# A change to a kernel

A Trainium2 kernel in Tile. Each change is traced through the code before it is run; then its result is given, and at the end why.

## The inputs

From the reference program:

~~~python
kernel_name = 'mk_gnn_ffn_d4_gnn_r8_af9ec4'
~~~

The reference program's inputs, by name, type and shape:

~~~text
x: float32 [384, 512]
src: int32 [6144]
dst: int32 [6144]
L0_gnn_Wv: float32 [512, 512]
L0_gnn_bv: float32 [512]
L0_gnn_Ww: float32 [1024, 1024]
L0_gnn_bw: float32 [1024]
L0_gnn_Wa: float32 [128, 1]
L0_gnn_ba: float32 [1]
L0_gnn_gamma: float32 [512]
L0_gnn_beta: float32 [512]
L1_gnn_W0: float32 [512, 512]
L1_gnn_b0: float32 [512]
L1_gnn_W1: float32 [512, 512]
L1_gnn_b1: float32 [512]
L1_gnn_W2: float32 [512, 512]
L1_gnn_b2: float32 [512]
L1_gnn_gn_weight: float32 [512]
L1_gnn_gn_bias: float32 [512]
L1_gnn_gn_mean_scale: float32 [512]
L1_ffn_w_up: float32 [256, 512]
L1_ffn_w_down: float32 [512, 256]
L2_gnn_W: float32 [512, 512]
L2_gnn_b: float32 [512]
L2_ffn_w_gating: float32 [512, 6]
L2_ffn_gamma: float32 [512]
L2_ffn_w1: float32 [6, 512, 256]
L2_ffn_w2: float32 [6, 256, 512]
L3_gnn_W_self: float32 [512, 512]
L3_gnn_W_neigh: float32 [512, 512]
L3_gnn_bias: float32 [512]
L3_gnn_gamma: float32 [512]
L3_gnn_beta: float32 [512]
L3_ffn_gate_w: float32 [64, 512]
L3_ffn_gate_b: float32 [64]
L3_ffn_w1: float32 [64, 512, 256]
L3_ffn_w3: float32 [64, 512, 256]
L3_ffn_w2: float32 [64, 256, 512]
~~~

## The kernel

This version passes the check below. Parts that the changes do not touch are left out, as marked.

~~~python
from contextlib import ExitStack
import concourse.bass as bass
import concourse.tile as tile
from concourse import mybir
from concourse._compat import with_exitstack
from concourse.ap import dram_disjoint_views
F32 = mybir.dt.float32
F16 = mybir.dt.float16
BF16 = mybir.dt.bfloat16
I32 = mybir.dt.int32
AF = mybir.ActivationFunctionType
OP = mybir.AluOpType
AX = mybir.AxisListType
P = 128
N = 384
NT = N // P
D = 512
KC = D // P
E = 6144
EC = E // P
H0 = 8
HD0 = D // H0
# ... lines 23 to 26 left out
NEG = -1.0e30
W_BUFS = 7
MORE = 4
PLACED = 3
STATIC = 7
SINGLES = 14
HALF = P // 2
FAR = 1.0e6
AHEAD = 4
GQ_BUFS = 8
FETCH = 7
LAG = 2
FILL = D
DIRECT = 2
BLOCKS = [(r,) for r in range(STATIC)]
_twos = [(r, r + 1) for r in range(SINGLES, 64, 2)]
for _r in range(STATIC, SINGLES):
    BLOCKS += _twos[:3] + [(_r,)]
    _twos = _twos[3:]
BLOCKS += _twos
GROUPS = [[(r,) for r in c] for c in (range(4), range(4, STATIC), range(STATIC, 11), range(11, SINGLES))]
_twos = [(r, r + 1) for r in range(SINGLES, 64, 2)]
GROUPS += [_twos[i:i + 5] for i in range(0, len(_twos), 5)]
class WeightStream:
    def __init__(self, loads, slots):
        self.loads, self.slots = loads, slots
        self.tiles, self.taken = [], 0
    def load(self, n=1):
        for _ in range(n):
            self.tiles.append(self.loads[len(self.tiles)]())
    def take(self, n=1, ahead=True):
        first, self.taken = self.taken, self.taken + n
        if ahead:
            self.load(max(0, min(len(self.loads), first + self.slots) - len(self.tiles)))
# ... lines 61 to 68 stand in the diff
                self.last = getattr(self.engine, name)(*args, **kwargs)
            return self.last
        return call
@with_exitstack
def gnn_ffn_kernel(ctx: ExitStack, tc: tile.TileContext, a, out: bass.AP):
    nc = tc.nc
    V, S, G, T = nc.vector, nc.scalar, nc.gpsimd, nc.tensor
    const = ctx.enter_context(tc.tile_pool(name="const", bufs=1))
    wpool = ctx.enter_context(tc.tile_pool(name="weights", bufs=W_BUFS))
    layers = ExitStack()
    act = layers.enter_context(tc.tile_pool(name="act", bufs=2, side="right"))
    rows = layers.enter_context(tc.tile_pool(name="rows", bufs=3, side="right"))
    sm = ctx.enter_context(tc.tile_pool(name="small", bufs=3))
    dram = ctx.enter_context(tc.tile_pool(name="dram", bufs=1, space=bass.MemoryType.DRAM))
    ps = ctx.enter_context(tc.tile_pool(name="ps", bufs=3, space=bass.MemoryType.PSUM))
    pt = ctx.enter_context(tc.tile_pool(name="pt", bufs=2, space=bass.MemoryType.PSUM))
    flip = [0]
    def evacuate(dst, src):
        flip[0] ^= 1
        if flip[0]:
            V.tensor_copy(dst, src)
        else:
            S.copy(dst, src)
    x = const.tile([P, NT, D], F32, name="x")
    for t in range(NT):
        (nc.scalar if t == 1 else nc.sync).dma_start(x[:, t, :], a["x"][t * P:(t + 1) * P, :])
    srci = const.tile([P, EC], I32, name="srci")
    dsti = const.tile([P, EC], I32, name="dsti")
    nc.scalar.dma_start(dsti, a["dst"].rearrange("(p c) -> p c", c=EC))
    nc.scalar.dma_start(srci, a["src"].rearrange("(p c) -> p c", c=EC))
    def load_kn(src, k, n, queue=nc.sync):
        def load():
            w = wpool.tile([P, 4 * D], F32, name="w8")
            v = w.rearrange("p (k n) -> p k n", k=k)
            queue.dma_start(v, src.rearrange("(k p) n -> p k n", p=P))
# ... lines 104 to 107 left out
            w = wpool.tile([P, 4 * D], F32, name="w8")
# ... lines 109 to 121 left out
    def load_expert(j, r):
        def load():
            with tc.issue_after(issued[-1].ins) if issued else ExitStack():
                e = r if r < STATIC else expert_of(order[0], r)
                own = j % (W_BUFS + MORE) < W_BUFS
                w = (wpool if own else more[0]).tile([P, 2, KC, 2 * P], F32, name="w8")
                for i, n in enumerate(("L3_ffn_w1", "L3_ffn_w3")):
                    last = nc.sync.dma_start(w[:, i], a[n][bass.ds(e, 1)].rearrange("o (p k) n -> p (o k) n", p=P))
                got = [w, None]
                second.append((own, e, got))
                while len(second) > (2 if j < E3 - 1 else 0):
                    own, e, to = second.pop(0)
                    to[1] = (late if own else more)[0].tile([P, 2, D], F32, name="w4")
                    last = nc.sync.dma_start(to[1], a["L3_ffn_w2"][bass.ds(e, 1)].rearrange("o (p k) n -> p (o k) n", p=P))
# ... lines 136 to 140 left out
    stream = WeightStream(
# ... lines 142 to 155 left out
    jp = const.tile([P, P], I32, name="jp")
    G.iota(jp, pattern=[[1, P]], base=0, channel_multiplier=-1)
    ident = const.tile([P, P], F32, name="ident")
    known = V.tensor_scalar(ident, jp, 0.0, None, op0=OP.is_equal)
    identb = const.tile([P, P], BF16, name="identb")
    V.tensor_scalar(identb, jp, 0.0, None, op0=OP.is_equal)
    before = const.tile([P, P], F32, name="before")
    V.tensor_scalar(before, jp, 0.0, None, op0=OP.is_lt)
    nodes = const.tile([P, N], F32, name="nodes")
    G.iota(nodes, pattern=[[1, N]], base=0, channel_multiplier=0, allow_small_or_imprecise_dtypes=True)
    down16 = const.tile([P, 16], F32, name="down16")
    G.iota(down16, pattern=[[-1, 16]], base=16, channel_multiplier=0, allow_small_or_imprecise_dtypes=True)
    up16 = const.tile([P, 16], F32, name="up16")
    G.iota(up16, pattern=[[1, 16]], base=0, channel_multiplier=0, allow_small_or_imprecise_dtypes=True)
    first8 = const.tile([P, 8, 8], F32, name="first8")
    G.iota(first8, pattern=[[-1, 8], [1, 8]], base=0, channel_multiplier=0, allow_small_or_imprecise_dtypes=True)
    V.tensor_scalar(first8, first8, 0.0, None, op0=OP.is_lt)
    trib = const.tile([P, P], BF16, name="trib")
    V.tensor_scalar(trib, jp, 0.0, None, op0=OP.is_gt)
    slots = const.tile([P, P], F32, name="slots")
    G.iota(slots, pattern=[[1, P]], base=1, channel_multiplier=0, allow_small_or_imprecise_dtypes=True)
    lane = const.tile([P, 1], F32, name="lane")
    G.iota(lane, pattern=[[0, 1]], base=1, channel_multiplier=1, allow_small_or_imprecise_dtypes=True)
    onesb = const.tile([P, P], BF16, name="onesb")
    V.memset(onesb, 1.0)
    ones = const.tile([P, P], F32, name="ones")
    V.memset(ones, 1.0)
    first_row = const.tile([64, 64], F32, name="first_row")
    V.tensor_scalar(first_row, nodes[:64, :64], -1.0, float(STATIC), op0=OP.mult, op1=OP.add)
    V.tensor_scalar(first_row, first_row, 0.0, 1000.0, op0=OP.max, op1=OP.mult)
    first_col = const.tile([64, 1], F32, name="first_col")
    V.tensor_scalar(first_col, lane[:64, :], -1.0, float(STATIC + 1), op0=OP.mult, op1=OP.add)
    V.tensor_scalar(first_col, first_col, 0.0, 1000.0, op0=OP.max, op1=OP.mult)
    eid = const.tile([64, 1], F32, name="eid")
# ... lines 190 to 195 stand in the diff
        return rooted
    def normalized(src, dst):
        st = sm.tile([P, 6], F32, name="st")
        mv = sm.tile([P, 2], F32, name="mv")
        rs = sm.tile([P, 1], F32, name="rs")
        V.bn_stats(st, src)
        V.bn_aggr(mv, st)
        rsqrt(rs, mv[:, 1:2], bias=eps)
        if dst is None:
            return mv[:, 0:1], rs
        return V.tensor_scalar(dst, src, mv[:, 0:1], rs, op0=OP.subtract, op1=OP.mult)
    def turn(src, xT, t, kc=KC, dt=F32):
        p = pt.tile([P, kc, P], dt, name="tp")
        for k in range(kc):
            T.transpose(p[:, k, :], src[:, k * P:(k + 1) * P], ident if dt == F32 else identb)
        return S.copy(xT[:, :, t * P:(t + 1) * P], p)
    def features(name="xT", kc=KC, dt=F32, pool=act, **kw):
        return pool.tile([P, kc, N], dt, name=name, **kw)
    def rows_tile():
        return act.tile([P, NT, D], F32, name="xn")
    def project(p, xT, t, w, kc=KC, start=True, stop=True):
        for k in range(kc):
            last = T.matmul(p, lhsT=xT[:, k, t * P:(t + 1) * P], rhs=w(k), start=start and k == 0,
                            stop=stop and k == kc - 1)
        return last
    def bc(v, shape, axis):
        return v.unsqueeze(axis).to_broadcast(shape)
    xn, xT = rows_tile(), features()
    with tc.issue_after(known.ins):
        for t in range(NT):
            normed = normalized(x[:, t, :], xn[:, t, :])
            started = turn(xn[:, t, :], xT, t)
    res = xn
    graph = layers.enter_context(tc.tile_pool(name="graph", bufs=1, side="right"))
    AT = graph.tile([P, NT, N], F32, name="AT")
# ... lines 231 to 233 left out
    mats = [dram.tile([N * N, H0], F32, name=f"mat{i}") for i in range(2)]
    attention = ExitStack()
    att = attention.enter_context(tc.tile_pool(name="att", bufs=1))
    vals = att.tile([P, NT, D], F32, name="vals")
    plin = att.tile([P, NT, H0], F32, name="plin")
    with ExitStack() as s1:
# ... lines 240 to 250 left out
        behind = ExitStack()
# ... lines 252 to 256 left out
        V.scalar_tensor_tensor(kidx, srcf, float(N), dstf, op0=OP.mult, op1=OP.add)
# ... lines 258 to 261 left out
        V.tensor_scalar(wa_lin, wa, 0.01, None, op0=OP.mult)
        wa_relu = one.tile([P, 2 * HD0], F32, name="wa_relu")
        V.tensor_scalar(wa_relu, wa, 0.99, None, op0=OP.mult)
# ... lines 265 to 268 left out
        heads = [P, H0, 2 * HD0]
# ... lines 270 to 276 left out
        hot = {}
# ... lines 278 to 288 left out
                pT = pt.tile([P, NT, P], BF16, name="tp")
# ... lines 290 to 294 left out
        for t in range(NT):
            sb = ep.tile([P, EL], F32, name="gq", bufs=GQ_BUFS)
            for cs in halves:
                p = ps.tile([P, D], F32, name="mm")
                shown = project(p, xT, t, lambda k: ww[k // 2][:, k % 2, cs])
# ... lines 300 to 304 left out
        for t in range(NT):
            with tc.issue_after(shown.ins), tc.issue_after(ended.ins):
                sb = ep.tile([P, EW], F32, name="gp", bufs=5)
                pp = wpool.tile([P, 4 * D], F32, name="w8")[:, :3 * D].bitcast(BF16).rearrange(
                    "p (i n) -> p i n", i=3)
                for h, cs in enumerate(halves):
                    p = ps.tile([P, D], F32, name="mm")
                    shown = project(p, xT, t, lambda k: ww[2 + k // 2][:, k % 2, cs])
# ... lines 313 to 325 left out
        with tc.tile_pool(name="pa", bufs=1, space=bass.MemoryType.PSUM) as pa:
            pc = [pa.tile([P, N], F32, name=f"pc{t}") for t in range(NT)]
# ... lines 328 to 342 left out
            sums, counts = {}, []
            def scatter(c):
                return G.indirect_dma_start(out=mats[c % 2],
                                     out_offset=bass.IndirectOffsetOnAxis(ap=kidx[:, c:c + 1], axis=0),
                                     in_=sums.pop(c), in_offset=None)
# ... lines 348 to 352 left out
                    z = [ps.tile([P, D], F32, name="mm") for h in range(2)]
# ... lines 354 to 373 left out
            for c in range(EC):
                behind = ExitStack()
# ... lines 376 to 386 left out
                if c + 1 < EC:
                    multi[c + 1] = multiplied(c + 1)
                    marks.append(counts[-1])
                gp, gq = fetched.pop(c)
                z = multi.pop(c)
                lin = ep.tile([P, H0], F32, name="lin8")
                V.tensor_copy(lin, gq[:, EW:])
                w8 = sums[c] = ep.tile([P, H0], F32, name="w8", bufs=6)
                wide = bc(wa_relu, [P, H0, 2 * HD0], 1)
                if z is None:
                    V.tensor_add(gp, gp, gq[:, :EW])
                    g3 = gp.rearrange("p (h k) -> p h k", h=H0)
                    done = V.scalar_tensor_tensor(g3, g3, 0.0, wide, op0=OP.max, op1=OP.mult)
                else:
                    relu = ep.tile([P, EW], F32, name="relu", bufs=2)
                    g3 = relu.rearrange("p (h k) -> p h k", h=H0)
                    HH = H0 // 2
                    for h in range(2):
                        c8 = slice(h * HH, (h + 1) * HH)
                        done = V.scalar_tensor_tensor(g3[:, c8, :], z[h].rearrange("p (h k) -> p h k", h=HH), 0.0,
                                                      wide[:, c8, :], op0=OP.max, op1=OP.mult)
                for h in range(by_scalar(c)):
                    j = ep.tile([P, 2 * HD0], F32, name="junk", bufs=2)
                    summed = S.activation(j, g3[:, h, :], AF.Identity, accum_out=w8[:, h:h + 1])
                marks.append(summed)
                with tc.issue_after(done.ins):
                    while later:
                        done = later.pop(0)()
                marks.append(done)
                added.append(g3[:, by_scalar(c):, :])
                later.append(lambda c=c, lin=lin: add_linear(c, lin))
                behind.close()
                if c in (4, 12, 20, 28):
                    with tc.issue_after(summed.ins):
                        stream.load()
                        if c == 4:
# ... lines 423 to 616 stand in the diff
    with tc.issue_after(started.ins):
        nc.scalar.dma_start(cols, a["L1_gnn_cols"])
    quant = ExitStack()
    qp = quant.enter_context(tc.tile_pool(name="quant", bufs=2))
    wq = qp.tile([P, 4 * D], BF16, name="wq", bufs=1)
    def ternary():
        w = stream.take()
        p = ps2.tile([P, 2], F32, name="acc")
        T.matmul(p, lhsT=ones, rhs=wscale, start=True, stop=True)
        V.tensor_scalar(wscale, p, 1.0 / (2 * D * P), 1e-5, op0=OP.mult, op1=OP.max)
        winv = sm.tile([P, 2], F32, name="winv")
        V.reciprocal(winv, wscale)
        for i in range(4):
            c = slice(i * D, (i + 1) * D)
            r = qp.tile([P, D], F32, name="rnd")
            V.tensor_scalar(r, w[:, c], winv[:, i // 2:i // 2 + 1], 1.0, op0=OP.mult, op1=OP.min)
# ... lines 633 to 639 stand in the diff
            pw = [ps.tile([P, D], F32, name="mm") for t in range(NT)]
            for k in range(KC):
                for t in range(NT):
# ... lines 643 to 649 stand in the diff
            p = ps2.tile([P, N], F32, name="acc")
            for s in range(NT):
                T.matmul(p, lhsT=xw[:, s, f * P:(f + 1) * P], rhs=SN[:, s, :], start=s == 0, stop=s == NT - 1)
            mean = sm.tile([P, 1], F32, name="mean")
            var = sm.tile([P, 1], F32, name="var")
            S.activation(hT[:, f, :], p, AF.Relu, bias=cols[:, i, f:f + 1], accum_out=mean)
            V.tensor_scalar(mean, mean, cols[:, 5, f:f + 1], 1.0 / N, op0=OP.mult, op1=OP.mult)
            V.tensor_scalar(hT[:, f, :], hT[:, f, :], mean, None, op0=OP.subtract)
            j = qp.tile([P, N], F32, name="sq")
            S.activation(j, hT[:, f, :], AF.Square, accum_out=var)
            rsqrt(var, var, bias=eps, scale=1.0 / N)
            V.tensor_mul(var, var, cols[:, 3, f:f + 1])
            V.tensor_scalar(hT[:, f, :], hT[:, f, :], var, cols[:, 4, f:f + 1], op0=OP.mult, op1=OP.add)
# ... lines 663 to 668 stand in the diff
    upq = wq[:, :2 * D].rearrange("p (k n) -> p k n", k=KC)
    downq = wq[:, 2 * D:].rearrange("p (k n) -> p k n", k=2)
    F1 = 2 * P
    less = const.tile([P, 1], F32, name="less")
    V.memset(less, -MAGIC)
    def quantized(src, q, i):
        big = sm.tile([P, 1], F32, name="big", bufs=6)
        V.tensor_reduce(big, src, AX.X, OP.max, apply_absolute_value=True)
        V.tensor_scalar(big, big, 1e-5, None, op0=OP.max)
        scale = sm.tile([P, 1], F32, name="scale")
        V.reciprocal(scale, big)
        V.tensor_scalar(scale, scale, 127.0, None, op0=OP.mult)
        r = qp.tile(list(src.shape), F32, name="rnd")
        V.tensor_scalar(r, src, scale, MAGIC, op0=OP.mult, op1=OP.add)
        S.activation(q, r, AF.Identity, bias=less)
        V.tensor_scalar(big, big, wscale[:, i:i + 1], 1.0 / 127.0, op0=OP.mult, op1=OP.mult)
        return big
    qT, q1T = features("qT", KC, BF16, qp), features("q1T", 2, BF16, qp)
    xn = rows_tile()
    qs, scales = [], []
    for t in range(NT):
        V.tensor_add(x[:, t, :], x[:, t, :], back[t])
        normalized(x[:, t, :], xn[:, t, :])
        qs.append(qp.tile([P, D], BF16, name="q", bufs=3))
        scales.append(quantized(xn[:, t, :], qs[t], 0))
    ups = []
    for t in range(NT):
        turn(qs[t], qT, t, KC, BF16)
        ups.append(ps2.tile([P, F1], F32, name="acc"))
        project(ups[t], qT, t, lambda k: upq[:, k, :])
    for t in range(NT):
        h1 = qp.tile([P, F1], F32, name="h1")
        V.tensor_scalar(h1, ups[t], scales[t], 127.0, op0=OP.mult, op1=OP.min)
        V.tensor_scalar(h1, h1, 0.0, MAGIC, op0=OP.max, op1=OP.add)
        V.tensor_scalar(h1, h1, MAGIC, None, op0=OP.subtract)
        qs[t] = qp.tile([P, F1], BF16, name="q1", bufs=3)
        scales[t] = quantized(h1, qs[t], 1)
    xn, xT = rows_tile(), features()
    for t in range(NT):
        turn(qs[t], q1T, t, 2, BF16)
        p = ps2.tile([P, D], F32, name="acc")
# ... lines 710 to 716 left out
    scaled = ExitStack()
# ... lines 718 to 723 left out
        p = ps.tile([P, D], F32, name="mm")
# ... lines 725 to 727 left out
    with tc.issue_after(shown.ins):
        gamma = row("L2_ffn_gamma")
    xn, xg = rows_tile(), rows_tile()
    for t in range(NT):
        p = ps2.tile([P, D], F32, name="acc")
# ... lines 733 to 735 left out
        S.activation(r, p, AF.Relu, scale=dis[:, t:t + 1])
# ... lines 737 to 740 left out
    moe = ctx.enter_context(tc.tile_pool(name="moe", bufs=2))
    def experts(xT, load, count, func, weights, weight):
        def hidden(e):
            gate, value, w2 = load()
# ... lines 745 to 747 left out
                p = ps.tile([P, N], F32, name="mm")
# ... lines 749 to 752 left out
                    p = ps.tile([P, N], F32, name="mm")
# ... lines 754 to 759 left out
                p = ps2.tile([P, D], F32, name="acc")
# ... lines 761 to 763 left out
        with tc.tile_pool(name="hidden", bufs=3) as hp:
            waiting = [hidden(0)]
            weights()
            for e in range(1, count):
                waiting.append(hidden(e))
                if e > 1:
                    output(e - 2, *waiting.pop(0))
            for e in (count - 2, count - 1):
                output(e, *waiting.pop(0))
# ... lines 773 to 779 left out
    xT = features()
# ... lines 781 to 791 left out
        p = ps2.tile([E2, N], F32, name="acc")
# ... lines 793 to 796 left out
        p = pt.tile([P, NT, E2], F32, name="tp")
# ... lines 798 to 807 left out
        V.tensor_tensor(comb, pr, bc(g1, sh6, 2), op=OP.is_equal)
        V.tensor_mul(comb, comb, bc(down16[:, :E2], sh6, 1))
        V.tensor_reduce(g2, comb, AX.X, OP.max)
        V.tensor_tensor(comb, comb, bc(g2, sh6, 2), op=OP.is_equal)
# ... lines 812 to 825 left out
    gamma, beta = row("L3_gnn_gamma"), row("L3_gnn_beta")
    b = row("L3_gnn_bias")
    xn, xT = rows_tile(), features()
# ... lines 829 to 833 left out
        p = ps.tile([P, D], F32, name="mm")
# ... lines 835 to 839 left out
    for t in range(NT):
        p = ps2.tile([P, D], F32, name="acc")
# ... lines 842 to 846 left out
        mean, rs = normalized(h, None)
        V.scalar_tensor_tensor(h, h, mean, gamma, op0=OP.subtract, op1=OP.mult)
# ... lines 849 to 852 left out
    xT = gT
# ... lines 854 to 862 left out
        p = ps.tile([P, E3], F32, name="mm")
# ... lines 864 to 882 left out
        V.tensor_scalar(rank, rank, 3.5, None, op0=OP.is_lt)
# ... lines 884 to 892 left out
    plain = T, V, S, G
    T, V, S, G = (InTurn(tc, engine) for engine in plain)
    layers.close()
    more.append(ctx.enter_context(tc.tile_pool(name="more", bufs=MORE, side="right", reuse_waits="tile")))
    stream.slots += MORE
    s3 = ExitStack()
    ex = s3.enter_context(tc.tile_pool(name="experts", bufs=2))
    pickb = moe.tile([P, NT, E3], BF16, name="pickb", bufs=1)
    V.tensor_copy(pickb, pick)
    prow = ps2.tile([E3, E3], F32, name="acc")
    for t in range(NT):
        T.matmul(prow, lhsT=onesb[:, :E3], rhs=pickb[:, t, :], start=t == 0, stop=t == NT - 1)
    pcol = ps2.tile([E3, 1], F32, name="acc")
    for t in range(NT):
        T.matmul(pcol, lhsT=pickb[:, t, :], rhs=onesb[:, 0:1], start=t == 0, stop=t == NT - 1)
    p = ps.tile([P, NT, E3], F32, name="mm")
    T.matmul(p, lhsT=trib, rhs=pickb, start=True, stop=False)
# ... lines 910 to 916 left out
    ahead = moe.tile([E3, E3], F32, name="ahead", bufs=1)
    V.scalar_tensor_tensor(ahead, crow, ccol, before[:E3, :E3], op0=OP.is_equal, op1=OP.mult)
    rankcol = moe.tile([E3, 1], F32, name="rankcol", bufs=1)
    V.scalar_tensor_tensor(ahead, crow, ccol, ahead, op0=OP.is_gt, op1=OP.add, accum_out=rankcol)
# ... lines 921 to 923 left out
    V.scalar_tensor_tensor(place0, p, 1.0, pick, op0=OP.add, op1=OP.mult)
    ordi = moe.tile([1, E3], I32, name="ordi", bufs=1)
    p = ps2.tile([1, E3], F32, name="acc")
    T.matmul(p, lhsT=eid, rhs=perm, start=True, stop=True)
# ... lines 928 to 934 left out
        p = pt.tile([P, KC, P], F32, name="tp")
# ... lines 936 to 951 left out
    for src in (place0, pick):
        p = (pt if src is place0 else ps).tile([E3, N], F32, name="tp" if src is place0 else "mm")
# ... lines 954 to 957 left out
    left = moe.tile([P, NT, E3], F32, name="left", bufs=1)
# ... lines 959 to 976 left out
    def choose(g):
        chosen[g] = []
        for b in GROUPS[g]:
# ... lines 980 to 984 left out
            else:
                src = place0 if b[0] < STATIC else place
# ... lines 987 to 990 left out
        p = ps.tile([P, len(blocks), 2, 6], F32, name="mm")
# ... lines 992 to 996 left out
    def table(g, p):
# ... lines 998 to 1004 left out
        src = ex.tile([P, n], I32, name=f"src{g}", bufs=1)
        dst = ex.tile([P, n], I32, name=f"dst{g}", bufs=1)
# ... lines 1007 to 1012 left out
        V.tensor_scalar(none, num, 0.0, FAR, op0=OP.is_equal, op1=OP.mult)
        V.scalar_tensor_tensor(node, num, -1.0, none, op0=OP.add, op1=OP.add)
        V.tensor_copy(src, node)
        V.scalar_tensor_tensor(none, num, 8.0, none, op0=OP.mult, op1=OP.add)
# ... lines 1017 to 1020 left out
        G.indirect_dma_start(out=rows_of[i % AHEAD], out_offset=None, in_=xnd,
                             in_offset=bass.IndirectOffsetOnAxis(ap=tables[BLOCKS[i]][0], axis=0),
                             bounds_check=N - 1, oob_is_err=False)
    def turned(i):
        p = pt.tile([P, KC, P], F32, name="tp")
# ... lines 1026 to 1034 left out
        p = ps.tile([P, 2, 2 * P], F32, name="mm")
# ... lines 1036 to 1043 left out
        p = pt.tile([P, 2, P], F32, name="tp")
# ... lines 1045 to 1047 left out
        hT = ex.tile([P, 2, P], F32, name="hT")
# ... lines 1049 to 1053 left out
        p = ps.tile([P, D], F32, name="mm") if direct else ps2.tile([P, D], F32, name="acc")
# ... lines 1055 to 1058 left out
        V.tensor_scalar(ye, p, tables[b][2], None, op0=OP.mult)
        if direct:
            return i, ye
        G.indirect_dma_start(out=shares[i % 4], out_offset=bass.IndirectOffsetOnAxis(ap=tables[b][1], axis=0),
                             in_=ye, in_offset=None, bounds_check=8 * N - 1, oob_is_err=False)
# ... lines 1064 to 1066 left out
            sums.extend(ps2.tile([P, D], F32, name="acc") for t in range(NT))
        to = moe.tile([P, N], F32, name="turn", bufs=2)
        V.tensor_scalar(to, nodes, tables[b][3], None, op0=OP.is_equal)
# ... lines 1070 to 1073 left out
    back = []
    def gathered_back(t):
        pool = more[0] if t == 0 else wpool
        parts_ = [(pool.tile([P, 4, D], F32, name="w8"), 4) for _ in range(2)]
# ... lines 1078 to 1093 left out
        for turn, dst in zip(turns, (place, weight)):
            p = ps.tile([P, NT, E3], F32, name="mm")
# ... lines 1096 to 1100 left out
        V.tensor_scalar(hasb, place, 0.5, None, op0=OP.is_gt)
        p = ps2.tile([P, E3], F32, name="acc")
# ... lines 1103 to 1105 left out
        V.scalar_tensor_tensor(most, p, float(N), limit, op0=OP.add, op1=OP.subtract)
# ... lines 1107 to 1109 left out
        turns.append(moe.tile([E3, N], F32, name="turn", bufs=2))
# ... lines 1111 to 1140 left out
        waiting = i, turned_hidden(hid), ws
# ... lines 1142 to 1166 left out
        others = [r[:, j, :] for r, m in others for j in range(m)]
# ... lines 1168 to 1172 left out
    T, V, S, G = plain
# ... lines 1174 to 1178 left out
        V.tensor_tensor(far, place, bc(limit, [P, NT, E3], 1), op=OP.is_gt)
        V.tensor_mul(far, far, weight)
        for r in range(E3):
            w = wpool.tile([P, 4 * D], F32, name="w8")
# ... lines 1183 to 1193 left out
                p = ps.tile([P, N], F32, name="mm")
# ... lines 1195 to 1197 left out
                p = ps.tile([P, N], F32, name="mm")
# ... lines 1199 to 1202 left out
                p = ps2.tile([P, D], F32, name="acc")
# ... lines 1204 to 1231 left out
~~~

## The check

Each version is built for the chip and then run in the instruction-level simulator with its race detector on. The run must end, and the outputs must be finite and agree with the reference within bounds. A version can fail by a data race, a semaphore race, a deadlock, NaN or inf, wrong values, a read of memory that it has not written, or a refusal by the build. The simulator fills memory that was never written with NaN and refuses most reads of bytes that still belong to an earlier tile. Tile gives a tile its slot at its first write; tiles of one tag take their slots in the order in which the code first writes them, while other ready work may be reordered; a deadlock over slots is found when the kernel is built.

## Change 1, to the kernel above

~~~diff
--- before.py
+++ after.py
@@ -61,8 +61,8 @@
         got = self.tiles[first:first + n]
         return got if n > 1 else got[0]
 class InTurn:
-    def __init__(self, tc, engine):
-        self.tc, self.engine, self.last = tc, engine, None
+    def __init__(self, tc, engine, last=None):
+        self.tc, self.engine, self.last = tc, engine, last
     def __getattr__(self, name):
         def call(*args, **kwargs):
             with self.tc.issue_after(self.last.ins) if self.last is not None else ExitStack():
@@ -190,6 +190,8 @@
     V.tensor_scalar(eid, lane[:64, :], -1.0, None, op0=OP.add)
     eps = const.tile([P, 1], F32, name="eps")
     V.memset(eps, LN_EPS)
+    less_half = const.tile([P, 1], F32, name="less_half")
+    V.memset(less_half, -0.5)
     def rsqrt(dst, src, bias=0.0, scale=1.0):
         rooted = S.activation(dst, src, AF.Sqrt, bias=bias, scale=scale)
         V.reciprocal(dst, dst)
@@ -423,194 +425,324 @@
                             bv = row("L0_gnn_bv")
             done = later.pop()()
             for c in range(EC - LAG, EC):
-                scatter(c)
-            with tc.issue_after(done.ins):
-                for t in range(NT):
-                    counted = V.tensor_copy(AT[:, t, :], pc[t])
+                scattered = scatter(c)
+            plain = T, V, S, G
+            T, V, S, G = (InTurn(tc, *e) for e in zip(plain, (counts[-1], done, summed, scattered)))
+            wv = stream.take(ahead=False)
+            def valued(t):
+                p = pt.tile([P, D], F32, name="tp")
+                project(p, xT, t, lambda k: wv[:, k, :], stop=False)
+                T.matmul(p, lhsT=ones[0:1, :], rhs=bv[0:1, :], start=False, stop=True)
+                return p
+            pv = [valued(0), valued(1)]
+            dis = graph.tile([P, NT], F32, name="dis")
+            for t in range(NT):
+                S.activation(AT[:, t, :], pc[t], AF.Identity, accum_out=dis[:, t:t + 1])
     ps2 = ctx.enter_context(tc.tile_pool(name="ps2", bufs=3, space=bass.MemoryType.PSUM))
-    up_rows = bc(up16, [P, 2, 16], 1)
-    down_rows = bc(down16, [P, 3, 16], 1)
-    def shifted(x, xn):
-        hot = sm.tile([P, 3, 16], F32, name="hot")
-        V.tensor_scalar(hot, xn[:, 64:112].rearrange("p (f k) -> p f k", f=3), 0.5, None, op0=OP.is_gt)
-        V.tensor_mul(hot, hot, down_rows)
-        top = sm.tile([P, 3], F32, name="top")
-        V.tensor_reduce(top, hot, AX.X, OP.max)
-        some = sm.tile([P, 3], F32, name="some")
-        V.tensor_scalar(some, top, 0.5, None, op0=OP.is_gt)
-        V.tensor_scalar(top, top, -1.0, 16.0, op0=OP.mult, op1=OP.add)
-        V.tensor_mul(top, top, some)
-        ints = sm.tile([P, 2], I32, name="ints")
-        V.scalar_tensor_tensor(ints[:, 0:1], top[:, 1:2], 16.0, top[:, 0:1], op0=OP.mult, op1=OP.add)
-        V.tensor_copy(ints[:, 1:2], top[:, 2:3])
-        sh = sm.tile([P, 2], I32, name="sh")
-        V.tensor_tensor(sh[:, 0:1], ints[:, 0:1], ints[:, 1:2], op=OP.logical_shift_left)
-        V.tensor_scalar(sh[:, 0:1], sh[:, 0:1], 255, None, op0=OP.bitwise_and)
-        V.tensor_tensor(sh[:, 1:2], ints[:, 0:1], ints[:, 1:2], op=OP.logical_shift_right)
-        ops = sm.tile([P, 2], F32, name="ops")
-        V.tensor_scalar(ops, xn[:, 39:41], 0.5, None, op0=OP.is_gt)
-        left = sm.tile([P, 1], F32, name="left1")
-        V.tensor_mul(left, ops[:, 0:1], ops[:, 1:2])
-        V.tensor_sub(ops[:, 1:2], ops[:, 1:2], left)
-        V.tensor_scalar(left, xn[:, 0:1], 0.5, None, op0=OP.is_gt)
-        V.tensor_scalar(ops, ops, left, None, op0=OP.mult)
-        shf = sm.tile([P, 2], F32, name="shf")
-        V.tensor_copy(shf, sh)
-        V.tensor_mul(shf, shf, ops)
-        ires = sm.tile([P, 1], I32, name="ires")
-        V.tensor_add(ires, shf[:, 0:1], shf[:, 1:2])
-        inib = sm.tile([P, 2], I32, name="inib")
-        V.tensor_scalar(inib[:, 0:1], ires, 15, None, op0=OP.bitwise_and)
-        V.tensor_scalar(inib[:, 1:2], ires, 4, None, op0=OP.logical_shift_right)
-        nib = sm.tile([P, 2], F32, name="nib")
-        V.tensor_copy(nib, inib)
-        V.tensor_add(left, ops[:, 0:1], ops[:, 1:2])
-        oh = sm.tile([P, 2, 16], F32, name="oh")
-        V.tensor_tensor(oh, up_rows, bc(nib, [P, 2, 16], 2), op=OP.is_equal)
-        V.tensor_scalar(oh, oh, left, 2.0, op0=OP.mult, op1=OP.mult)
-        c = x[:, 128:160]
-        V.tensor_add(c, c, oh.rearrange("p f k -> p (f k)"))
-    behind = ExitStack()
-    behind.enter_context(tc.issue_after(counted.ins))
+    for t, p in enumerate(pv):
+        S.copy(vals[:, t, :], p)
     p = ps2.tile([P, NT], F32, name="acc")
     for t in range(NT):
         for s in range(NT):
-            turned = T.matmul(p[:, t:t + 1], lhsT=AT[:, s, t * P:(t + 1) * P], rhs=ones[:, 0:1], start=s == 0,
-                              stop=s == NT - 1)
+            T.matmul(p[:, t:t + 1], lhsT=AT[:, s, t * P:(t + 1) * P], rhs=ones[:, 0:1], start=s == 0, stop=s == NT - 1)
+    A1 = graph.tile([P, NT, N], F32, name="A1")
+    SN = graph.tile([P, NT, N], F32, name="SN")
+    rdeg = graph.tile([P, N], F32, name="rdeg")
     dcol = graph.tile([P, NT], F32, name="dcol")
+    rcol = graph.tile([P, NT], F32, name="rcol")
+    for t in range(NT):
+        V.tensor_copy(A1[:, t, :], AT[:, t, :])
+        V.tensor_add(A1[:, t, t * P:(t + 1) * P], A1[:, t, t * P:(t + 1) * P], ident)
+    V.tensor_scalar(dis, dis, 1.0, None, op0=OP.add)
     V.tensor_scalar(dcol, p, 1.0, None, op0=OP.add)
-    rcol = graph.tile([P, NT], F32, name="rcol")
     V.tensor_scalar(rcol, p, 1.0, None, op0=OP.max)
     V.reciprocal(rcol, rcol)
-    A1 = graph.tile([P, NT, N], F32, name="A1")
-    SN = graph.tile([P, NT, N], F32, name="SN")
-    dis = graph.tile([P, NT], F32, name="dis")
-    for t in range(NT):
-        V.tensor_copy(A1[:, t, :], AT[:, t, :])
-        V.tensor_add(A1[:, t, t * P:(t + 1) * P], A1[:, t, t * P:(t + 1) * P], ident)
-    V.tensor_reduce(dis, A1, AX.X, OP.add)
-    rsqrt(dcol, dcol)
-    rooted = rsqrt(dis, dis)
-    wv = stream.take(ahead=False)
-    def valued(t):
-        p = pt.tile([P, D], F32, name="tp")
-        project(p, xT, t, lambda k: wv[:, k, :], stop=False)
-        last = T.matmul(p, lhsT=ones[0:1, :], rhs=bv[0:1, :], start=False, stop=True)
-        return last, S.copy(vals[:, t, :], p)
-    def along(col):
+    S.activation(dcol, dcol, AF.Sqrt)
+    S.activation(dis, dis, AF.Sqrt)
+    V.reciprocal(dcol, dcol)
+    V.reciprocal(dis, dis)
+    def along(col, dst):
         p = ps2.tile([P, N], F32, name="acc")
         for t in range(NT):
-            last = T.matmul(p[:, t * P:(t + 1) * P], lhsT=col[:, t:t + 1].to_broadcast([P, P]), rhs=ident, start=True,
-                            stop=True)
-        return p, last
-    with tc.issue_after(turned.ins), tc.issue_after(rooted.ins):
-        first, _ = valued(0)
-    with tc.issue_after(first.ins):
-        dinv, _ = along(dcol)
-        rdeg, last = along(rcol)
-    with tc.issue_after(last.ins):
-        for t in (1, 2):
-            _, copied = valued(t)
-    for t in range(NT):
-        V.scalar_tensor_tensor(SN[:, t, :], A1[:, t, :], dcol[:, t:t + 1], dinv, op0=OP.mult, op1=OP.mult)
-    for t in range(NT):
-        V.tensor_mul(AT[:, t, :], AT[:, t, :], rdeg)
-    behind.close()
+            T.matmul(p[:, t * P:(t + 1) * P], lhsT=col[:, t:t + 1].to_broadcast([P, P]), rhs=ident, start=True,
+                     stop=True)
+        S.copy(dst, p)
     hT = features()
     wscale = sm.tile([P, 2], F32, name="wscale", bufs=1)
     with ExitStack() as s2:
         mp = s2.enter_context(tc.tile_pool(name="mp", bufs=1))
         with tc.issue_after(summed.ins):
             gamma, beta = row("L0_gnn_gamma"), row("L0_gnn_beta")
-        with tc.issue_after(counted.ins):
-            for t in range(NT):
-                V.tensor_add(x[:, t, :], x[:, t, :], beta)
+        spare = act.tile([P, NT, D], F32, name="y", bufs=1)
+        dinv = spare[:, 2, :N]
+        along(dcol, dinv)
+        along(rcol, rdeg)
+        S.copy(vals[:, 2, :], valued(2))
+        wtern = stream.tiles[stream.taken + 1]
+        junk = spare[:, 0:2, :].rearrange("p a d -> p (a d)")
+        for i in range(2):
+            S.activation(junk, wtern[:, i * 2 * D:(i + 1) * 2 * D], AF.Abs, accum_out=wscale[:, i:i + 1])
+        for t in range(NT):
+            V.tensor_add(x[:, t, :], x[:, t, :], beta)
+        for t in range(NT):
+            V.tensor_mul(SN[:, t, :], A1[:, t, :], dinv)
         J = N // 2
         PAIRS = H0 // 2
-        read, turned_y = [], []
-        def scored(t):
-            m = mp.tile([P, H0, N], F32, name="m", bufs=2)
-            for half in range(2):
-                c = slice(half * J, (half + 1) * J)
-                m0, m1 = (mp.tile([P, J, H0], F32, name=f"m{i}", bufs=2) for i in range(2))
-                for v, mat in zip((m0, m1), mats):
-                    loaded = nc.sync.dma_start(v, mat[t * P * N:(t + 1) * P * N, :].rearrange("(p j) h -> p j h", j=N)[:, c, :])
-                V.tensor_max(m[:, :, c].rearrange("p h j -> p j h"), m0, m1)
-            mx = sm.tile([P, H0], F32, name="mx")
-            V.tensor_reduce(mx, m, AX.X, OP.max)
-            V.tensor_scalar(mx, mx, NEG / 10, None, op0=OP.max)
-            V.tensor_add(mx, mx, plin[:, t, :])
-            V.tensor_sub(mx, plin[:, t, :], mx)
-            den = sm.tile([P, H0], F32, name="den")
-            read.append(loaded)
-            def exped(h):
-                S.activation(m[:, h, :], m[:, h, :], AF.Exp, bias=mx[:, h:h + 1], accum_out=den[:, h:h + 1])
-            py = ps2.tile([P, PAIRS, P], F32, name="acc")
-            exped(0)
-            exped(1)
+        cut = [slice(half * J, (half + 1) * J) for half in range(2)]
+        m, others, es = {}, {}, {}
+        mx2 = [mp.tile([P, 2, H0], F32, name="mx2", bufs=3) for t in range(NT)]
+        mx = [mp.tile([P, H0], F32, name="mx", bufs=3) for t in range(NT)]
+        den = [mp.tile([P, H0], F32, name="den", bufs=3) for t in range(NT)]
+        read = []
+        def loaded(t, half):
+            if half == 0:
+                m[t] = mp.tile([P, N, H0], F32, name="m", bufs=3)
+            others[t, half] = mp.tile([P, J, H0], F32, name="m1", bufs=2)
+            for v, mat in zip((m[t][:, cut[half], :], others[t, half]), mats):
+                read.append(nc.sync.dma_start(
+                    v, mat[t * P * N:(t + 1) * P * N, :].rearrange("(p j) h -> p j h", j=N)[:, cut[half], :]))
+        def joined(t, half):
+            c = m[t][:, cut[half], :]
+            V.tensor_tensor(c, c, others.pop((t, half)), op=OP.max)
+            V.tensor_reduce(mx2[t][:, half, :], c.rearrange("p j h -> p h j"), AX.X, OP.max)
+        def offset(t):
+            V.scalar_tensor_tensor(mx[t], mx2[t][:, 0, :], NEG / 10, mx2[t][:, 1, :], op0=OP.max, op1=OP.max)
+            V.tensor_add(mx[t], mx[t], plin[:, t, :])
+            V.tensor_sub(mx[t], plin[:, t, :], mx[t])
+        def exped(t, h):
+            e = es[t, h] = mp.tile([P, N], F32, name="e", bufs=4)
+            S.activation(e, m[t][:, :, h], AF.Exp, bias=mx[t][:, h:h + 1], accum_out=den[t][:, h:h + 1])
+        ets = {}
+        def turned_scores(t, i):
+            for h in (2 * i, 2 * i + 1):
+                p = pt.tile([P, NT, P], F32, name="tp") if i % 2 else ps.tile([P, NT, P], F32, name="mm")
+                e = es.pop((t, h))
+                for j in range(NT):
+                    T.transpose(p[:, j, :], e[:, j * P:(j + 1) * P], ident)
+                ets[t, h] = p
+        def copied(t, i):
+            for h in (2 * i, 2 * i + 1):
+                et = mp.tile([P, NT, P], F32, name="et", bufs=4)
+                S.copy(et, ets[t, h])
+                ets[t, h] = et
+        def times_values(t, i):
+            if i == 0:
+                summed_[t] = ps2.tile([P, PAIRS, P], F32, name="acc")
+            for j in range(NT):
+                for o in range(2):
+                    h = 2 * i + o
+                    T.matmul(summed_[t][o * HD0:(o + 1) * HD0, i, :], lhsT=vals[:, j, h * HD0:(h + 1) * HD0],
+                             rhs=ets[t, h][:, j, :], start=j == 0, stop=j == NT - 1)
+        def heads(t):
+            for h in range(4):
+                exped(t, h)
+                if h == 1:
+                    turned_scores(t, 0)
+                    yield
+            turned_scores(t, 1)
+            yield
             for i in range(PAIRS):
-                ets = []
-                for h in (2 * i, 2 * i + 1):
-                    p = pt.tile([P, NT, P], F32, name="tp")
-                    for j in range(NT):
-                        T.transpose(p[:, j, :], m[:, h, j * P:(j + 1) * P], ident)
-                    et = mp.tile([P, NT, P], F32, name="et", bufs=4)
-                    if h + 2 < H0:
-                        exped(h + 2)
-                    S.copy(et, p)
-                    ets.append(et)
-                for j in range(NT):
-                    for o, et in enumerate(ets):
-                        h = 2 * i + o
-                        T.matmul(py[o * HD0:(o + 1) * HD0, i, :], lhsT=vals[:, j, h * HD0:(h + 1) * HD0],
-                                 rhs=et[:, j, :], start=j == 0, stop=j == NT - 1)
-            yT = mp.tile([P, PAIRS, P], F32, name="yT")
-            turned_y.append(S.copy(yT, py))
+                copied(t, i)
+                if i + 2 < PAIRS:
+                    exped(t, 2 * i + 4)
+                    exped(t, 2 * i + 5)
+                times_values(t, i)
+                if i + 2 < PAIRS:
+                    turned_scores(t, i + 2)
+                yield
+        summed_ = {}
+        def turned_back(t):
             p = ps.tile([P, D], F32, name="mm")
             for i in range(PAIRS):
-                T.transpose(p[:, i * P:(i + 1) * P], yT[:, i, :], ident)
-            V.tensor_scalar(den, den, 1e-30, None, op0=OP.max)
-            V.reciprocal(den, den)
-            return p, den
-        wtern = stream.tiles[stream.taken + 1]
-        with tc.issue_after(copied.ins):
-            for i in range(2):
-                weighed = S.activation(mp.tile([P, 2 * D], F32, name="abs"), wtern[:, i * 2 * D:(i + 1) * 2 * D], AF.Abs,
-                             accum_out=wscale[:, i:i + 1])
-        def finished(t, py, den):
-            y = mp.tile([P, D], F32, name="yt")
-            V.tensor_mul(y.rearrange("p (h d) -> p h d", h=H0),
-                         py.rearrange("p (h d) -> p h d", h=H0), bc(den, [P, H0, HD0], 2))
-            lo = mp.tile([P, D], F32, name="lo")
-            S.activation(lo, y, AF.Relu, scale=-1.0)
+                T.transpose(p[:, i * P:(i + 1) * P], yTs[t][:, i, :], ident)
+            yield
+            y = ys[t] = mp.tile([P, D], F32, name="yt", bufs=2)
+            V.tensor_scalar(den[t], den[t], 1e-30, None, op0=OP.max)
+            V.reciprocal(den[t], den[t])
+            V.tensor_mul(y.rearrange("p (h d) -> p h d", h=H0), p.rearrange("p (h d) -> p h d", h=H0),
+                         bc(den[t], [P, H0, HD0], 2))
+        ys, los = {}, {}
+        def elu(t):
+            lo = los[t] = mp.tile([P, D], F32, name="lo", bufs=2)
+            S.activation(lo, ys[t], AF.Relu, scale=-1.0)
             S.activation(lo, lo, AF.Exp, scale=-1.0)
+        def stats(src):
+            st = mp.tile([P, 6], F32, name="st1", bufs=6)
+            mv = mp.tile([P, 2], F32, name="mv1", bufs=6)
+            V.bn_stats(st, src)
+            V.bn_aggr(mv, st)
+            return mv
+        def rooted(mv):
+            rs = mp.tile([P, 1], F32, name="rs1", bufs=6)
+            G.tensor_tensor(rs, mv[:, 1:2], eps, op=OP.add)
+            G.tensor_tensor(rs, rs, less_half, op=OP.pow)
+            return rs
+        def residual(t):
+            y = ys[t]
             V.scalar_tensor_tensor(y, y, 0.0, res[:, t, :], op0=OP.max, op1=OP.add)
-            V.scalar_tensor_tensor(y, lo, -1.0, y, op0=OP.add, op1=OP.add)
-            mean, rs = normalized(y, None)
-            V.scalar_tensor_tensor(y, y, mean, gamma, op0=OP.subtract, op1=OP.mult)
+            yield
+            V.scalar_tensor_tensor(y, los[t], -1.0, y, op0=OP.add, op1=OP.add)
+            yield
+            mvs[t] = stats(y)
+        mvs = {}
+        def scaled(t, rs):
+            y = ys[t]
+            V.scalar_tensor_tensor(y, y, mvs[t][:, 0:1], gamma, op0=OP.subtract, op1=OP.mult)
+            yield
             V.scalar_tensor_tensor(x[:, t, :], y, rs, x[:, t, :], op0=OP.mult, op1=OP.add)
-            normalized(x[:, t, :], lo)
-            V.tensor_add(x[:, t, :], x[:, t, :], lo)
-            shifted(x[:, t, :], lo)
-            xn = mp.tile([P, D], F32, name="xnt")
-            normalized(x[:, t, :], xn)
-            return xn
+            yield
+            mvs[t] = stats(x[:, t, :])
+        def normed(t, rs, lo):
+            mean = mvs[t][:, 0:1]
+            V.tensor_scalar(lo, x[:, t, 0:112], mean, rs, op0=OP.subtract, op1=OP.mult)
+            off = mp.tile([P, 2], F32, name="off", bufs=3)
+            V.scalar_tensor_tensor(off[:, 0:1], mean, -1.0, rs, op0=OP.mult, op1=OP.mult)
+            V.tensor_scalar(off[:, 1:2], rs, 1.0, None, op0=OP.add)
+            S.activation(x[:, t, :], x[:, t, :], AF.Identity, bias=off[:, 0:1], scale=off[:, 1:2])
+        def shifted(t0, n, xn):
+            hot = mp.tile([P, 3 * n, 16], F32, name=f"hot{n}", bufs=1)
+            V.tensor_scalar(hot.rearrange("p (g f) k -> p g (f k)", g=n), xn[:, :, 64:112], 0.5, None, op0=OP.is_gt)
+            ops = mp.tile([P, n, 2], F32, name=f"ops{n}", bufs=1)
+            V.tensor_scalar(ops, xn[:, :, 39:41], 0.5, None, op0=OP.is_gt)
+            V.tensor_mul(hot, hot, bc(down16, [P, 3 * n, 16], 1))
+            V.tensor_tensor(ops[:, :, 1:2], ops[:, :, 1:2], ops[:, :, 0:1], op=OP.is_gt)
+            yield
+            top = mp.tile([P, 3 * n], F32, name=f"top{n}", bufs=1)
+            V.tensor_reduce(top, hot, AX.X, OP.max)
+            mark = mp.tile([P, n, 1], F32, name=f"mark{n}", bufs=1)
+            V.tensor_scalar(mark, xn[:, :, 0:1], 0.5, None, op0=OP.is_gt)
+            ints = mp.tile([P, n, 3], I32, name=f"ints{n}", bufs=1)
+            V.tensor_scalar(ints.rearrange("p g f -> p (g f)"), top, -1.0, 16.0, op0=OP.mult, op1=OP.add)
+            V.tensor_mul(ops, ops, mark.to_broadcast([P, n, 2]))
+            V.tensor_scalar(ints, ints, 15, None, op0=OP.bitwise_and)
+            yield
+            V.tensor_add(mark, ops[:, :, 0:1], ops[:, :, 1:2])
+            value = mp.tile([P, n, 1], I32, name=f"value{n}", bufs=1)
+            V.scalar_tensor_tensor(value, ints[:, :, 1:2], 16.0, ints[:, :, 0:1], op0=OP.mult, op1=OP.add)
+            sh = mp.tile([P, n, 2], I32, name=f"sh{n}", bufs=1)
+            V.tensor_tensor(sh[:, :, 0:1], value, ints[:, :, 2:3], op=OP.logical_shift_left)
+            V.tensor_tensor(sh[:, :, 1:2], value, ints[:, :, 2:3], op=OP.logical_shift_right)
+            V.tensor_scalar(sh[:, :, 0:1], sh[:, :, 0:1], 255, None, op0=OP.bitwise_and)
+            yield
+            shf = mp.tile([P, n, 2], F32, name=f"shf{n}", bufs=1)
+            V.tensor_mul(shf, sh, ops)
+            ires = mp.tile([P, n, 1], I32, name=f"ires{n}", bufs=1)
+            V.tensor_add(ires, shf[:, :, 0:1], shf[:, :, 1:2])
+            inib = mp.tile([P, 2 * n], I32, name=f"inib{n}", bufs=1)
+            nibs = inib.rearrange("p (g f) -> p g f", f=2)
+            V.tensor_scalar(nibs[:, :, 0:1], ires, 15, None, op0=OP.bitwise_and)
+            V.tensor_scalar(nibs[:, :, 1:2], ires, 4, None, op0=OP.logical_shift_right)
+            yield
+            oh = mp.tile([P, 2 * n, 16], F32, name=f"oh{n}", bufs=1)
+            V.tensor_tensor(oh, bc(up16, [P, 2 * n, 16], 1), bc(inib, [P, 2 * n, 16], 2), op=OP.is_equal)
+            o = oh.rearrange("p (g f) k -> p g (f k)", g=n)
+            V.scalar_tensor_tensor(o, o, 2.0, mark.to_broadcast([P, n, 32]), op0=OP.mult, op1=OP.mult)
+            c = x[:, t0:t0 + n, 128:160]
+            V.tensor_add(c, c, o)
         pw0 = []
-        def begun(t, xn):
+        xw0 = act.tile([P, NT, D], F32, name="y", bufs=1)
+        def begun(t, mv, rs):
+            xn = mp.tile([P, D], F32, name="lo", bufs=2)
+            V.tensor_scalar(xn, x[:, t, :], mv[:, 0:1], rs, op0=OP.subtract, op1=OP.mult)
             turn(xn, hT, t)
             p = ps.tile([P, D], F32, name="mm")
             project(p, hT, t, lambda k: w0[:, k, :])
             pw0.append(p)
-        with tc.issue_after(weighed.ins):
-            soft = [scored(0), scored(1)]
-        xn0 = finished(0, *soft[0])
-        soft.append(scored(2))
-        shown = turned_y[-1]
+        def begun_kept(t):
+            if t == 1:
+                S.activation(xw0[:, t, :], pw0[t], AF.Identity, scale=dcol[:, t:t + 1])
+            else:
+                V.tensor_scalar(xw0[:, t, :], pw0[t], dcol[:, t:t + 1], None, op0=OP.mult)
+        def every(g):
+            for _ in g:
+                pass
+        def at(t):
+            S.copy(yT_(t), summed_[t])
+            back = turned_back(t)
+            yield
+            every(back)
+            yield
+            elu(t)
+            yield
+            every(residual(t))
+            rs = rooted(mvs[t])
+            yield
+            every(scaled(t, rs))
+            rs = rooted(mvs[t])
+            yield
+            ls = mp.tile([P, 1, 112], F32, name="ls", bufs=2)
+            normed(t, rs, ls[:, 0, :])
+            yield
+            every(shifted(t, 1, ls))
+            mv = stats(x[:, t, :])
+            rs = rooted(mv)
+            yield
+            begun(t, mv, rs)
+            yield
+            begun_kept(t)
+            yield
+        def steps(g, n=1):
+            for _ in range(n):
+                next(g)
+        yTs = {}
+        def yT_(t):
+            yTs[t] = mp.tile([P, PAIRS, P], F32, name="yT")
+            return yTs[t]
+        for half in range(2):
+            loaded(0, half)
+        for t in range(NT):
+            for half in range(2):
+                joined(t, half)
+                if t + 1 < NT:
+                    loaded(t + 1, half)
+            offset(t)
         with tc.issue_after(read[-1].ins):
             w0 = stream.take()
-        begun(0, xn0)
-        for t in (1, 2):
-            begun(t, finished(t, *soft[t]))
+        every(heads(0))
+        hd1, at0 = heads(1), at(0)
+        steps(hd1)
+        steps(at0)
+        steps(hd1)
+        steps(at0)
+        steps(hd1)
+        steps(at0)
+        steps(hd1)
+        steps(at0)
+        every(hd1)
+        hd2, at1 = heads(2), at(1)
+        steps(hd2)
+        steps(at1)
+        steps(hd2)
+        steps(at0)
+        steps(at1)
+        steps(at0)
+        steps(hd2)
+        steps(at1)
+        steps(at0)
+        steps(hd2)
+        steps(at1)
+        steps(at0)
+        steps(at1)
+        steps(hd2)
+        steps(at1)
+        steps(hd2)
+        shown = S.last
+        at2 = at(2)
+        steps(at2)
+        steps(at1)
+        steps(at2)
+        steps(at0)
+        steps(at2)
+        steps(at1)
+        steps(at2)
+        steps(at2)
+        steps(at1)
+        steps(at2)
+        steps(at2)
+        steps(at2)
+        steps(at2)
+        counted = V.last
+        T, V, S, G = plain
     attention.close()
     late.append(ctx.enter_context(tc.tile_pool(name="late", bufs=7)))
     cols = const.tile([P, 6, KC], F32, name="cols")
@@ -633,7 +765,7 @@
             V.tensor_scalar(r, r, -1.0, MAGIC, op0=OP.max, op1=OP.add)
             V.tensor_scalar(wq[:, c], r, MAGIC, None, op0=OP.subtract)
     for i in range(3):
-        xw = act.tile([P, NT, D], F32, name="y", bufs=1)
+        xw = act.tile([P, NT, D], F32, name="y", bufs=1) if i > 0 else xw0
         pw = pw0
         if i > 0:
             w = stream.take()
@@ -643,7 +775,10 @@
                     T.matmul(pw[t], lhsT=hT[:, k, t * P:(t + 1) * P], rhs=w[:, k, :], start=k == 0,
                              stop=k == KC - 1)
         for t in range(NT):
-            evacuate(xw[:, t, :], pw[t])
+            if i > 0 and t == 1:
+                S.activation(xw[:, t, :], pw[t], AF.Identity, scale=dcol[:, t:t + 1])
+            elif i > 0:
+                V.tensor_scalar(xw[:, t, :], pw[t], dcol[:, t:t + 1], None, op0=OP.mult)
         hT = features()
         back = [ps.tile([P, D], F32, name="mm") for t in range(NT)] if i == 2 else None
         for f in range(KC):
@@ -663,6 +798,8 @@
         if i == 0:
             with tc.issue_after(counted.ins):
                 ternary()
+                for t in range(NT):
+                    V.tensor_mul(AT[:, t, :], AT[:, t, :], rdeg)
     for f in range(KC):
         for t in range(NT):
             T.transpose(back[t][:, f * P:(f + 1) * P], hT[:, f, t * P:(t + 1) * P], ident)
~~~

### Trace

1. The hunks in order.
 - `InTurn` takes an optional starting `last`.
 - A new `less_half` [P,1] constant holds -0.5.
 - The engines become `InTurn` from the last scatters until `T, V, S, G = plain`. `valued(0/1)` uses pt tag "tp". `dis` comes from `accum_out`, and `rdeg` becomes an SBUF tile.
 - `SN` loses its row factor, and `dcol` moves onto `xw`.
 - `spare` and `xw0` share act tag "y" (one slot).
 - Attention is split into the generators `heads(t)` and `at(t)`, woven by hand. Tags: "mm" (ps, 3), "tp" (pt, 2), "acc" (ps2, 3), and "m", "m1", "e", "et", "yT", "yt", "lo" in `mp`.
 - `rooted` uses GpSimd `pow`.
 - In the L1 loop, `xw0` is used for i == 0 and `dcol` scaling is applied for i > 0. The `AT`·`rdeg` product moves after `ternary()`.

2. `InTurn`. The call does `with self.tc.issue_after(self.last.ins)`, then records the new instruction. Each later call on that engine is therefore queued behind the previous one, in code order. `T, V, S, G` are variables of `gnn_ffn_kernel`, and `turn`, `project` and `normalized` read them as closure variables. Inside the region `turn`'s `S.copy` and `T.transpose` are thus also pinned. Freedom to reorder within T, V, S or G is gone, so every slot must be released by something that does not sit behind its own claimant.

3. Degrees and normalisation. `dis` is the row sum of `pc[t]`; adding 1.0 gives the old row sum of `A1`, which added `ident`. `SN[:, t, :] = A1 * dinv`, while the old form also multiplied by `dcol[:, t]`. The product `lhsT=xw[:, s, ...]`, `rhs=SN[:, s, :]` contracts over the partition, so scaling row s of `xw` by `dcol[:, s]` gives the same sum. For i == 0 `begun_kept` scales, and for i > 0 the loop does. Printed uses of `SN` are only this product. The values agree.

4. `AT * rdeg`. `rdeg` is written by `along(rcol, rdeg)` before use. The unscaled `AT` is read by the degree matmuls and the `A1` copies, both earlier in code, so Tile tracks the write-after-read. Closed.

5. Tag "y". `spare` holds `dinv` (`spare[:, 2, :N]`) and `junk` (`spare[:, 0:2, :]`, 1024 wide, matching `2 * D`). Its last readers are the `SN` multiplies. `xw0` is first written in `begun_kept`, much later on V and S. No cycle arises there.

6. PSUM totals. ps 3 + pt 2 + pa 3 = 8 banks, and after `pa` closes ps 3 + pt 2 + ps2 3 = 8. The Trainium skill's PSUM page gives 8 banks per partition, so no spare bank exists. `pv[0]` and `pv[1]` hold both pt slots across the `pa` close. They are read by `S.copy(vals[:, t, :], p)` before `valued(2)` claims a third. Closed.

7. Operands. `rooted` on GpSimd reads `mv`, `eps` and `less_half`, all SBUF. `turned_back`'s `tensor_mul` has one PSUM input. `S.activation` with `scale=dcol[:, t:t+1]` is a per-partition pointer operand. In `shifted` the views have matching sizes for n = 1: `hot` as [P,1,48] against `xn[:, :, 64:112]`. Whether the builder takes `pow` on GpSimd is not settled by the Trainium skill.

8. SBUF. "m" is 3 × 12288 and "m1" 2 × 6144, 49152 in all. The old "m", "m0" and "m1" came to 24576 + 24576 = 49152. Other growth is a few tiles, and the full total cannot be formed.

9. The segments of `heads(t)`, by yields.
 - H1: heads 0,1; `turned_scores(t, 0)` claims two ps.
 - H2: heads 2,3; `turned_scores(t, 1)` claims two pt.
 - H3: `copied(t, 0)` frees two ps; `turned_scores(t, 2)` claims two ps.
 - H4: `copied(t, 1)` frees two pt; `turned_scores(t, 3)` claims two pt, since `pt.tile(...) if i % 2`.
 - H5: `copied(t, 2)` frees two ps.
 - H6: `copied(t, 3)` frees two pt.

 The segments of `at(t)`: A1 copies `yT`; A2 `turned_back` (one ps, claimed and consumed); A3 `elu`; A4 `residual`; A5 `scaled`; A6 `normed`; A7 `shifted`; A8 `begun` (one pt in `turn`, one ps kept); A9 `begun_kept`.

10. First trips. `every(heads(0))` runs H1 to H6 alone. Then come hd1 H1, at0 A1, hd1 H2, at0 A2 (ps: 2 + 1 = 3, fits), hd1 H3, at0 A3, hd1 H4, at0 A4, and `every(hd1)` runs H5 and H6. No `turn` happens while pt is held. "e" (4) is safe: each tile is transposed before the fourth following one is written. "et" (4) likewise is read by `times_values` before reuse.

11. Second weave, read from the `steps` lines: hd2 H1, at1 A1, hd2 H2, at0 A5, at1 A2, at0 A6, hd2 H3, at1 A3, at0 A7, hd2 H4, at1 A4, **at0 A8**, at1 A5, hd2 H5, at1 A6, hd2 H6. Counts: hd2 takes six steps; at0 took A1 to A4 earlier and takes four here. So `begun(0)` falls after H4 and before H6. Which pt slot does its `turn` get?

12. At that point hd2 H4 has written `p = pt.tile(...)` for h = 6 and h = 7, filling both "tp" slots. `begun(0)` calls `turn(xn, hT, t)`, whose `p = pt.tile([P, kc, P], dt, name="tp")` is a third live tile of that tag. A tile is 4 × 128 × 4 = 2048 bytes, one whole bank. The first `T.transpose` into it must wait until the tile of h = 6 is released, which needs its only reader, `S.copy(et, ets[t, h])` in `copied(2, 3)`, in H6.

13. Can that reader run earlier? `S` is `InTurn`. Between A8 and H6 the S sequence begins with `return S.copy(xT[:, :, t * P:(t + 1) * P], p)` from `turn` itself, and the H6 copies are queued behind it by the chain of `issue_after`. That copy reads what the blocked `T.transpose` writes.

 The ring is: transpose of `begun(0)` → slot of h = 6 → `S.copy` in `copied(2, 3)` → `S.copy` of `turn` → transpose of `begun(0)`. Every edge is certain, and no schedule avoids it.

14. Remaining places. ps at A8: H3's two tiles plus `pw0[0]` make three, and H5's copies free two. Those copies lie behind A8 on S, but A8's matmuls have a free third slot, so ps adds no cycle. at1's and at2's `begun` come after H6, when pt is empty. At the end `pw0[0]` is consumed in A9 after at2 A2, which is served by the slots H5 freed. `yT`, with one slot, is read by A2 of one `at` before A1 of the next.

15. Weighing. Arithmetic, the "y" tag and the ps tag close. The pt tag does not: three "tp" tiles are needed live with two slots, and pinned S order forbids the release. The slot cycle should be reported when the kernel is built, before any value exists. A refusal over an operand such as `pow` is only a possibility. The forecast is a deadlock over the pt slots at `begun(0)`.

Verdict before the run: it deadlocks (chance of passing: 4 in 100).

### Result

The version deadlocked.

~~~text
DeadlockException: Deadlock detected!
Tile w8_3515 (needed by I-3516, InstDMACopy from kernel.py::111) is waiting for a slot of tag 'w8' (without tag= or offset=, a tile's tag is its name) of pool 'weights' (bufs=7); all of that tag's slots are held by w8_1116, w8_1505, w8_1896, w8_2893, w8_2895, w8_2897, w8_2900.
Tile tp_3252 (needed by I-3253, InstMatmult from kernel.py::69) is waiting for a slot of tag 'tp' (without tag= or offset=, a tile's tag is its name) of pool 'pt' (bufs=2); all of that tag's slots are held by tp_3233, tp_3237.
If the tiles on a line above must be live at the same time, raise bufs= for their tag or give some of them another tag.
  line 1365, in kernel: with tile.TileContext(nc) as tc:
~~~

## Trying a fix

Steps 11 to 13 of the trace found this ring: `tp_3252`, first written by I-3253, is the `turn` tile of `begun(0)`, and `tp_3233` and `tp_3237` are the H4 tiles of heads 6 and 7. The waiting `w8_3515` is likely a consequence, since `w0` stays held until `begun` reads it. `steps(at0)` must follow H6.

~~~diff
--- before.py
+++ after.py
@@ -722,5 +722,4 @@
         steps(hd2)
         steps(at1)
-        steps(at0)
         steps(at1)
         steps(hd2)
@@ -728,4 +727,5 @@
         steps(hd2)
         shown = S.last
+        steps(at0)
         at2 = at(2)
         steps(at2)
~~~

After H6 both "tp" tiles have been copied out, so `begun(0)` finds a slot. Its "mm" tile and that of `turned_back(2)` need two of three slots, and A9 still follows A8. The "lo", "mv1" and "rs1" tiles find free slots in this order. With `w0` read, the weight load should proceed. The remaining risk is a fault hidden by the deadlock: `pow` on GpSimd, or a left-out line. A pass is the likelier outcome. Chance of passing: 80 in 100.

The patched version passed the check.

The pass confirms that `begun(0)` after H6 closes no ring; the patched version was not run on a chip. It cures the fault and gives up one overlap: A8 no longer stands between H4 and H6. "`steps(at0)` must follow H6" is too strong: at A8 `summed_[2]` holds one of three "acc" slots, so that tag could serve `turn`. The "w8" reading rests on left-out loads; the pass fits it.

## Why change 1 failed

A tile can take a slot only after the last reader of the tile that holds it, and that reader may not be queued behind something that needs the new tile. The slot counts come from the `tile_pool` lines and the fixed order from `InTurn`. Before the change, `scored(t)` copied each head's "tp" tile out within its own pass, S was not chained, and `begun(0, xn0)` came after `scored(2)`.

On a chip. The build stops while the instructions are being ordered, so no program exists and nothing reaches a chip.

The trace in hindsight. The forecast before the run was right, and by the real cause. The deciding steps are 11 to 13, and they hold.

Step 10's sentence that no `turn` happens while pt is held speaks of the first weave, and it holds there. Step 14 holds for the order it counts: at A8 the two tiles of H3 leave a third ps slot for `pw0[0]`.

The doubt in step 7 over `pow` on GpSimd is settled for the build and simulator, since the patched version keeps those lines. Step 8 formed no total; the patched version also fits.

To carry over. When generators are woven by hand under a fixed order per engine, list for each step the live tiles of each tag, in PSUM and in SBUF, and check that the instruction freeing a slot is not queued, directly or through other waits, behind one that needs that slot.
